# A change to a kernel

A Trainium2 kernel in raw Bass. Each change is traced through the code before it is run; then its result is given, and at the end why.

## The inputs

From the reference program:

~~~python
kernel_name = 'mk_conv_preact_d2_conv_nchw768_r2_ae757d'
~~~

The reference program's inputs, by name, type and shape:

~~~text
x: float32 [8, 384, 32, 32]
L0_conv_w_qkv: float32 [1152, 384]
L0_conv_w_proj: float32 [384, 384]
L0_conv_b_proj: float32 [384]
L1_conv_proj_w: float32 [384, 384, 3, 3]
L1_conv_proj_b: float32 [384]
L1_conv_off_w: float32 [18, 384, 3, 3]
L1_conv_off_b: float32 [18]
L1_conv_mask_w: float32 [9, 384, 3, 3]
L1_conv_mask_b: float32 [9]
L1_conv_gamma: float32 [384]
L1_conv_beta: float32 [384]
~~~

## The kernel

This version passes the check below. Parts that the changes do not touch are left out, as marked.

~~~python
import concourse.bass as bass
from concourse import mybir
from contextlib import ExitStack
import numpy as np
BATCH, CH, HW, PIX = 8, 384, 32, 1024
PART = 128
CT = CH // PART
HEADS, HD = 8, 48
PAIRS = HEADS // 2
HEAD_B = 64
PAIR_ROWS = HEAD_B + HD
QK_COLS = PAIR_ROWS + 1
GN_GROUPS = 32
GN_EPS, BN_EPS = 1e-5, 1e-5
TAPS, KX, KY = 9, 3, 3
MAX_OFF = HW // 4
NEAR_OFF = 3
OFF_CH = 3 * TAPS
LO_ROW, GRID_ROW = 32, 64
ONES_ROW = GRID_ROW + 2 * TAPS
CONV_TILES = PART // LO_ROW
HALF = 512
QT = PIX // PART
TILE_ROWS = HW // QT
VCOL = 2 * HD + 1
SCALE = HD ** -0.5
W_SCALE = 256.0
W_UN = 1.0 / W_SCALE
MAX_ROW, MAX_UNIT = HD, 16.0
P_BUFS, LAG = 4, 3
PAD = HW + 2
STEPS = HEADS * QT
UNITS = 2 * TAPS
BOX_R, BOX_C = 8, 16
BOX_Y, BOX_X = HW // BOX_R, HW // BOX_C
BOXES = BOX_Y * BOX_X
HALF_ROWS = HALF // HW
UNIT_COUNT = 8
HX_COLS = 400
CONVS = 3 * CT * CT
M_COLS = 1120
def unit(u):
    half, tap = divmod(u, TAPS)
    return (half,) + divmod(tap, KY)
def column_window(u, g, reach):
    kx = unit(u)[1]
    return max(0, BOX_C * g + 1 - kx - reach), min(HW, BOX_C * (g + 1) + 1 - kx + reach)
def row_windows(u, reach):
    half, _, ky = unit(u)
    base = half * HALF_ROWS
    rows = [(r, max(0, BOX_R * r + 1 - ky - reach - base), min(HALF_ROWS, BOX_R * (r + 1) + 1 - ky + reach - base))
            for r in range(BOX_Y)]
    return [(r, lo, hi) for r, lo, hi in rows if lo < hi]
# ... lines 54 to 57 left out
        rows = row_windows(u, reach)
# ... lines 59 to 74 left out
def per_unit(reach):
    return 4 if reach == NEAR_OFF else 8
def ring(reach):
    return 4 if reach == NEAR_OFF else 2
def weight(reach):
    return UNIT_COUNT // per_unit(reach)
def ahead(u, c, reach):
    return divmod(u * per_unit(reach) + c + ring(reach), per_unit(reach))
GROUPS_AT, SHIFT_AT = 18, 20
STATS_AT = {4 + 2 * n: n for n in range(2 * CT)}
NORM_AT = {24: 0, 32: 1, 40: 2}
TRANSPOSE_AT = {38: ("oT", 0, 0), 39: ("oT", 0, 1), 54: ("oT", 1, 0), 55: ("oT", 1, 1), 61: ("oT", 2, 0)}
BIAS_AT = {12: (0,), 13: (1,), 14: (2,)}
Y_AT, Y_STATS_AT = TAPS + 1, TAPS + 2
READERS = {"v": "AD", "qk": "AD", "max": "D", "maxT": "A", "gn": "D", "oT": "AD", "proj": "D", "comb": "AD",
           "pos": "A", "mask": "D", "reach": "D", "hx": "A", "hy": "D"}
QK = [("qk", i, w, h) for i in range(PAIRS) for w in range(2) for h in range(2)]
MAXIMA = [("max", i, n) for i in range(PAIRS) for n in range(4 * QT)]
DRAIN = QK[0:LAG + 1]
GN_FILL = QK[LAG + 1:LAG + 3]
POS_FILL = [("v", n) for n in range(6)]
HX_FILL = [("v", 6), ("v", 7)]
def slot_fills():
    samples, convs, maxima, made = [[] for _ in range(UNITS)], [[] for _ in range(UNITS)], list(MAXIMA), list(QK[LAG + 3:])
    convs[0] = made[:2]
    made = made[2:]
    due = []
    for u in range(1, UNITS):
        samples[u], maxima = maxima[:4], maxima[4:]
        convs[u], due = due, []
        convs[u] += made[:2]
        made = made[2:]
        count = 2 if u < 5 else 4
        convs[u] += maxima[:count]
        maxima = maxima[count:]
        due = [("maxT", n[1]) for n in samples[u] + convs[u] if n[0] == "max" and n[2] == 4 * QT - 1]
    if maxima or made or due != [("maxT", PAIRS - 1)]:
        raise ValueError("all chunks must have a slot")
    return samples, convs
SAMPLE_FILL, CONV_FILL = slot_fills()
def beside(u, start):
    fills = CONV_FILL[u] if start else []
    if u + 2 >= UNITS:
        return fills
    return [("pos", u + 2)] + fills[:1] + [("mask", u + 2)] + fills[1:]
def spots(n):
    return ([2, 6] + [13 + 13 * k // max(1, n - 2) for k in range(n - 2)])[:n]
def step_chunks(s, start):
    out = [TRANSPOSE_AT[s]] if s in TRANSPOSE_AT else []
    return out + ([("gn", 0)] if start and s == GROUPS_AT else [])
def with_readers(names):
    return [(n, READERS[n[0]], 1) for n in names]
def start_chunks():
    out = [("gn", 0)] + [("v", n) for n in range(QT)] + QK[0:4]
    for i in range(PAIRS):
        for k in range(4):
            out += MAXIMA[(4 * i + k) * QT:(4 * i + k + 1) * QT]
            if i + 1 < PAIRS:
                out.append(QK[4 * (i + 1) + k])
        out.append(("maxT", i))
    return with_readers(out)
def batch_chunks(start):
    out = sum((step_chunks(s, start) for s in range(STEPS)), [])
    out += (DRAIN if start else []) + [("oT", CT - 1, 1)]
    out += [("proj", t, h) for t in range(CT) for h in range(2)]
    out += (GN_FILL[:1] if start else []) + [("gn", 1)] + (GN_FILL[1:] if start else [])
    fill = POS_FILL if start else [None] * len(POS_FILL)
    out += [fill[0], ("comb",), fill[1], fill[2], ("pos", 0), ("mask", 0), fill[3], ("reach",), fill[4], ("pos", 1),
            fill[5], ("mask", 1)]
    return with_readers([n for n in out if n])
# ... lines 145 to 162 left out
START = start_chunks()
BEFORE_TAPS, LAST_BEFORE = batch_chunks(True), batch_chunks(False)
if (len(BEFORE_TAPS) + len(tap_chunks(NEAR_OFF, True))) % 2:
    BEFORE_TAPS = [(("pass", ""), "", 1)] + BEFORE_TAPS
PER_BATCH = BEFORE_TAPS + tap_chunks(NEAR_OFF, True)
def reads(chunks, who):
    return sum(w for _, r, w in chunks if (r != "" if who == "F" else who in r))
class Section:
    def __init__(self, chunks, before, batch=0):
        self.chunks, self.follows, self.start = chunks, bool(before), len(before)
        self.index = {n: g for g, (n, _, _) in enumerate(chunks)}
        self.base = {w: batch * reads(PER_BATCH, w) + reads(before, w) for w in "FAD"}
    def at(self, name, who):
        return self.base[who] + reads(self.chunks[:self.index[name] + 1], who)
    def bank(self, name):
        return (self.start + self.index[name]) % 2
    def replaced(self, name):
        g = self.index[name] - 2
        if g >= 0:
            return [(w, self.base[w] + reads(self.chunks[:g + 1], w)) for w in self.chunks[g][1]]
        return [(w, self.base[w]) for w in "AD"] if self.follows else []
def start_section():
    return Section(START, [])
def before_taps(b, final=False):
    return Section(LAST_BEFORE if final else BEFORE_TAPS, START, b)
def tap_section(b, reach, final=False):
    return Section(tap_chunks(reach, not final), START + (LAST_BEFORE if final else BEFORE_TAPS), b)
for _final in (False, True):
# ... lines 191 to 193 left out
DVE_STEPS = [s for s in range(STEPS) if s % 2 == 0]
POOL_STEPS = [s for s in range(STEPS) if s not in DVE_STEPS]
START_LINKS, BATCH_LINKS = 3, 19
GN_LINKS = 3
PER_M = UNITS * UNIT_COUNT
PER_P = UNITS * CT
PER_HATS, PER_SPLIT_HATS = UNITS, UNITS - 1
BOTH = HEAD_B + OFF_CH
def build(nc, x, wqk, wv, wp, wd, wc, bias_p, bias_c, bias_d, gamma, beta, c16, grid, c32, out, x1_d, y_d):
    fp32, fp16, bf16 = mybir.dt.float32, mybir.dt.float16, mybir.dt.bfloat16
    ALU, ACT, AX = mybir.AluOpType, mybir.ActivationFunctionType, mybir.AxisListType
    ctx = ExitStack()
    with ctx:
        def sb(name, shape, dt):
            return ctx.enter_context(nc.sbuf_tensor(name, shape, dt))
        def sem(name):
            return ctx.enter_context(nc.semaphore(name))
        X1 = sb("X1", [128, CT, PIX], fp32)
        XA = sb("XA", [128, CT, 2, PIX], fp16)
        XB = sb("XB", [128, 2, CT, PIX], fp16)
        XP = sb("XP", [128, 2, CT, PAD, PAD], fp16)
        QK4 = sb("QK4", [128, 4, PAIRS, PIX], fp16)
        QH, QL, KH, KL = [QK4[:, n, :, :] for n in range(4)]
        VS = sb("VS", [128, QT, HEADS, VCOL + 1], fp16)
        P32 = sb("P32", [128, P_BUFS, PIX], fp32)
        PL = sb("PL", [128, P_BUFS, PIX], fp16)
        TAPW = CT * CH
        WALL = sb("WALL", [128, (2 * TAPS + 2) * TAPW], fp16)
        WQK = sb("WQK", [128, 2, CT, 2 * PAIRS, QK_COLS], fp16)
        WP = sb("WP", [128, 2, CT, CH], fp16)
        WC = sb("WC", [128, CT * TAPS, 2 * OFF_CH], fp16)
        SEL = sb("SEL", [128, 2 * TAPS + BOX_Y + BOX_X + 1, 128], fp16)
        C32 = sb("C32", [128, 128 + 128 + HEAD_B + 6], fp32)
        BIAS = sb("BIAS", [128, 4, CT], fp32)
        CBIAS = sb("CBIAS", [128, 2], fp32)
        MXP = sb("MXP", [128, 2, 2 * QT, 2], fp32)
        MX = sb("MX", [128, 2 * QT], fp32)
        MR = sb("MR", [2 * QT, 128], fp16)
        ORS = sb("ORS", [128, QT], fp32)
        ST6 = sb("ST6", [128, 6, 6], fp32)
        MV = sb("MV", [128, 2], fp32)
        GM = sb("GM", [128, 8], fp32)
        BST = sb("BST", [128, CT, 2 * BATCH, 6], fp32)
        BMV = sb("BMV", [128, CT, 2], fp32)
        BSC = sb("BSC", [128, 4, CT], fp32)
        POSS = sb("POSS", [128, PIX], fp16)
        RMX = sb("RMX", [128, 1], fp32)
        FAR = sb("FAR", [1, 2], mybir.dt.int32)
        FMX = sb("FMX", [1, 2], fp32)
        XR = XA[:, :, :, :].rearrange("p t a n -> p (t a n)").bitcast(fp32).rearrange("p (t n) -> p t n", t=CT)
        XN = P32[:, 0:CT, :]
        CV = P32[:, CT, :]
        TV = P32[:, CT, :]
        PHL = P32[:, 0:CT, :].bitcast(fp16).rearrange("p t n -> p (t n)") \
            .rearrange("p (b a t n) -> p b a t n", b=2, a=2, t=CT)
        PLF = PL[:, :, :].rearrange("p a n -> p (a n)")
        HX = PLF[:, 0:8 * HX_COLS].bitcast(fp32).rearrange("p (b g n) -> p b g n", b=2, g=BOX_X)
        H16 = PLF[:, 8 * HX_COLS:8 * HX_COLS + HALF]
        HL = sb("HL", [128, 2, HALF], fp16)
        XT = XB[:, :, :, :].rearrange("p a t n -> p (a t n)").rearrange("p (a j c) -> p a j c", a=2, j=BOXES)
        ON = XP[:, :, :, :, :].rearrange("p a t h w -> p (a t h w)")[:, 0:2 * CT * PIX].bitcast(fp32) \
            .rearrange("p (q c) -> p q c", q=QT)
        YS = XP[:, :, :, :, :].rearrange("p a t h w -> p (a t h w)")[:, 0:2 * CT * PIX].bitcast(fp32) \
# ... lines 257 to 259 left out
        CLIP, MSK = M32[0:BOTH, 0:HALF], M32[0:BOTH, HALF:2 * HALF]
        MHL = sb("MHL", [128, 2, M_COLS], fp16)
        WDH, WDL, WVO = 0, TAPS * TAPW, 2 * TAPS * TAPW
        SELP, SELM, SELY, SELX, ZERO = 0, TAPS, 2 * TAPS, 2 * TAPS + BOX_Y, 2 * TAPS + BOX_Y + BOX_X
        IDENT, GMAT, CMB, COL = C32[:, 0:128], C32[:, 128:256], C32[:, 256:256 + HEAD_B], 256 + HEAD_B
        IS_POS, IS_MASK, NEG_POS, IS_LO, MHALF, MAX_UNITS = [C32[:, COL + n:COL + n + 1] for n in range(6)]
        G = [ctx.enter_context(nc.psum_tensor(f"G{n}", [128, HALF], fp32)) for n in range(2)]
        R6 = ctx.enter_context(nc.psum_tensor("R6", [128, 6, HALF], fp32))
        ST = [R6[:, 2 * n:2 * n + 2, :].rearrange("p a n -> p (a n)") for n in range(2)]
        O = [R6[:, 4 + n, 0:QT * (HD + 1)].rearrange("p (q d) -> p q d", q=QT) for n in range(2)]
# ... lines 270 to 277 left out
        chunk_full = sem("chunk_full")
        act_read = sem("act_read")
# ... lines 280 to 286 left out
        xa_high = sem("xa_high")
        xn_ready = sem("xn_ready")
        conv_full = sem("conv_full")
        conv_read = sem("conv_read")
        x_split = sem("x_split")
        x_biased = sem("x_biased")
        xph_ready = sem("xph_ready")
        xpl_ready = sem("xpl_ready")
        max_ready = sem("max_ready")
        maxrow_in = sem("maxrow_in")
        scores_full = sem("scores_full")
        p_exp = sem("p_exp")
        p_low_dve = sem("p_low_dve")
        p_low_pool = sem("p_low_pool")
        pv_done = sem("pv_done")
        o_norm = sem("o_norm")
        x1_out = sem("x1_out")
        mask_ready = sem("mask_ready")
        pos_ready = sem("pos_ready")
# ... lines 306 to 343 left out
        START_PIECES = CT + 1
# ... lines 345 to 347 left out
        def staged(n, k):
            src, cols, dst = pieces[n]
            s = stage[n % 3][:, 0:cols]
            if len(dst) == 2:
                return s.rearrange("p (m a d) -> p m a d", a=2, d=HD)[:, :, k, :]
            if dst[0][0].shape[1:] != s.shape[1:]:
                return s.rearrange("p (m d) -> p m d", d=OFF_CH)
            return s
        NP = len(pieces)
        QKF = QK4[:, :, :, :].rearrange("p a i n -> p (a i n)")
# ... lines 358 to 360 left out
        XS = len(x_ring)
        FINAL = [BATCH - 1] + list(range(BATCH - 1))
        def YF(k):
            if k % 4 == 0:
                return YS[:, :, :].rearrange("p t n -> p (t n)")
            return WALL[:, (k % 4 - 1) * 2 * CT * PIX:k % 4 * 2 * CT * PIX].bitcast(fp32)
        def XF(k):
            return x_ring[k % XS]
        X1F, YSF = x_ring[0], YS[:, :, :].rearrange("p t n -> p (t n)")
        SELF = SEL[:, :, :].rearrange("p a n -> p (a n)")
        START_NAMES = [n for n, _, _ in START]
        def cols_of(h):
            return slice(h * HALF, (h + 1) * HALF)
        def high_view(s):
            return P32[:, s % P_BUFS, :].bitcast(bf16).rearrange("p (n two) -> p n two", two=2)[:, :, 1]
        def slot(u, c, reach):
            size = M_COLS // ring(reach)
            return (u * per_unit(reach) + c) % ring(reach) * size
        def in_boxes(a):
            return a.rearrange("p (g y x) -> p g y x", g=BOX_X, x=BOX_C)
        def inside(a):
            return a[:, 1:HW + 1, 1:HW + 1].rearrange("p y (g x) -> p g y x", g=BOX_X)
        def tap_sections(eng, b, final):
            near, far = [tap_section(b, reach, final) for reach in (NEAR_OFF, MAX_OFF)]
            near.base = far.base = {w: eng.snap(v) for w, v in near.base.items()}
            return {NEAR_OFF: near, MAX_OFF: far}
        def by_reach(eng, far, taps):
            with eng.If(far < 1):
                taps(NEAR_OFF)
            with eng.Else():
                taps(MAX_OFF)
        block = ctx.enter_context(nc.Block())
        @block.sync
        def _(sp):
            def load_x(b):
                sp.dma_start(X1F, x[bass.ds(b, 1), :, :].rearrange("a p n -> (a p) n")).then_inc(x_in, 16)
            def load_next(b):
                sp.dma_start(XR.rearrange("p t n -> p (t n)"),
                             x[bass.ds(b, 1), :, :].rearrange("a p n -> (a p) n")).then_inc(xa_in, 16)
            def maxima_row(i):
                for hd in range(2):
                    sp.dma_start(QH[hd * HEAD_B + MAX_ROW:hd * HEAD_B + MAX_ROW + 1, i, :],
                                 MR[hd * QT:(hd + 1) * QT, :]).then_inc(maxrow_in, 16)
            def load_piece(n):
                if n >= 3:
                    sp.wait_ge(w_low, n - 2)
                sp.dma_start(stage[n % 3][:, 0:pieces[n][1]], pieces[n][0]).then_inc(stage_in[n % 3], 16)
# ... lines 408 to 422 left out
            def x1_done(b, final):
                sp.wait_ge(dve_read, before_taps(b, final).at(("proj", CT - 1, 1), "D"))
            for i in range(PAIRS):
                sp.wait_ge(act_read, start_section().at(("maxT", i), "A"))
                maxima_row(i)
            if BATCH > 1:
                with sp.Fori(0, BATCH - 1) as b:
# ... lines 430 to 435 left out
                    for i in range(PAIRS):
                        sp.wait_ge(act_read, tap_section(b, NEAR_OFF).at(("maxT", i), "A"))
                        maxima_row(i)
            x1_done(BATCH - 1, True)
# ... lines 440 to 452 left out
        def _(pool):
            XPV = XP[:, :, :, :, :].rearrange("p a t h w -> p (a t) h w")
            def group_rstd(count):
                pool.wait_ge(gn_var, count)
                pool.tensor_tensor(GM[:, 4:5], GM[:, 3:4], MHALF, ALU.pow).then_inc(gn_rstd, 1)
            wqk_cols = WQK[:, :, :, :, :].rearrange("p a t m n -> p (a t m) n")
            pool.memset(wqk_cols[:, :, HD:HEAD_B], 0.0)
            pool.memset(wqk_cols[:, :, PAIR_ROWS:QK_COLS], 0.0)
            pool.memset(POSS[:, :], 0.0)
            pool.memset(CBIAS[:, :], 0.0)
            pool.memset(RMX[:, :], 0.0)
            pool.memset(VS[:, :, :, 2 * HD:2 * HD + 1], 1.0).then_inc(cleared, 1)
            pool.memset(FMX[:, :], 0.0).then_inc(y_out, 16)
            pool.wait_ge(consts_in, 16 * 9)
            group_rstd(1)
            def batch(b, final):
                for s in POOL_STEPS:
                    pool.wait_ge(p_exp, b * STEPS + s + 1)
                    pool.tensor_tensor(PL[:, s % P_BUFS, :], P32[:, s % P_BUFS, :], high_view(s),
                                       ALU.subtract).then_inc(p_low_pool, 1)
                    if not final and s == GROUPS_AT + 1:
                        group_rstd(b * 2 + 2)
                pool.wait_ge(chunk_full, before_taps(b, final).at(("oT", CT - 1, 1), "F"))
                zeros = SEL[:, ZERO, 0:PAD].unsqueeze(1).to_broadcast([128, 2 * CT, PAD])
                pool.tensor_tensor(XPV[:, :, 0, :], zeros, zeros, ALU.add)
# ... lines 478 to 482 left out
                def hat_halves(u, split_0, read_count):
                    v, low = TV[:, cols_of(u % 2)], H16
                    pool.wait_ge(dve_read, read_count)
                    pool.tensor_tensor(low, v, IS_LO.to_broadcast([128, HALF]), ALU.mult).then_inc(hats_scaled, 1)
                    pool.wait_ge(hats_scaled, split_0 + u)
                    pool.tensor_tensor(HL[:, u % 2, :], v, low, ALU.subtract).then_inc(hl_ready, 1)
# ... lines 489 to 497 left out
                    def split_m(u, c):
                        o, cols = slot(u, c, reach), made(u, reach)[c][4]
                        pool.wait_ge(m_high, m_0 + (u * per_unit(reach) + c + 1) * weight(reach))
                        pool.tensor_tensor(MHL[:, 1, o:o + cols], M32[:, o:o + cols], MHL[:, 0, o:o + cols],
                                           ALU.subtract).then_inc(m_low, weight(reach))
# ... lines 503 to 527 left out
        def _(act):
            def chunk(sec, name):
                act.wait_ge(chunk_full, sec.at(name, "F"))
                return G[sec.bank(name)]
            def split_piece(n):
                act.wait_ge(stage_in[n % 3], 16 * (n // 3 + 1))
                for k, (hi, lo) in enumerate(pieces[n][2]):
                    last = act.activation(hi, staged(n, k), ACT.Copy, scale=W_SCALE)
                last.then_inc(w_high, 1)
            def next_halves(t, b):
                if t > 0:
                    act.wait_ge(x_split, b * CT + t)
                act.activation(XF32, XR[:, t, :], ACT.Identity, bias=GM[:, 5:6],
                               scale=GM[:, 4:5]).then_inc(xa_norm, 1)
                act.wait_ge(xa_norm, b * CT + t + 1)
                act.activation(XA[:, t, 0, :], XF32, ACT.Copy).then_inc(xa_high, 1)
            def bias_residual(t):
                act.activation(X1[:, t, :], X1[:, t, :], ACT.Identity, bias=BIAS[:, 0, t:t + 1]).then_inc(x_biased, 1)
            def read_chunk(name, sec, b):
                if name[0] == "v":
                    act.activation(VS[:, name[1], :, HD:2 * HD],
                                   chunk(sec, name)[:, 0:CH].rearrange("p (h d) -> p h d", d=HD),
                                   ACT.Copy, scale=W_UN).then_inc(act_read, 1)
                if name[0] == "qk":
                    _, i, w, h = name
                    ps = chunk(sec, name)
                    if w == 0:
                        act.activation(QH[0:PAIR_ROWS, i, cols_of(h)], ps[0:PAIR_ROWS, :], ACT.Copy,
                                       scale=W_UN).then_inc(act_read, 1)
                    else:
                        act.activation(KH[0:QK_COLS, i, cols_of(h)], ps[0:QK_COLS, :], ACT.Identity,
                                       bias=MAX_UNITS[0:QK_COLS, :], scale=W_UN).then_inc(act_read, 1)
                if name[0] == "oT":
                    act.activation(XB[:, 0, name[1], cols_of(name[2])], chunk(sec, name)[:, :],
                                   ACT.Copy).then_inc(act_read, 1)
                if name[0] == "maxT":
                    ps = chunk(sec, name)
                    if not (isinstance(b, int) and b == 0 and name[1] == 0):
                        act.wait_ge(maxrow_in, b * 32 * PAIRS + 32 * name[1])
                    act.activation(MR[:, :], ps[0:2 * QT, 0:128], ACT.Copy,
                                   scale=-1.0 / MAX_UNIT).then_inc(act_read, 1)
            act.wait_ge(cleared, 1)
            for n in range(START_PIECES):
                split_piece(n)
            act.wait_ge(consts_in, 16 * 9)
            act.wait_ge(half_bias, 1)
            act.wait_ge(gn_shift, 1)
            for t in range(CT):
                next_halves(t, 0)
            act.wait_ge(x_in, 16)
            for t in range(CT):
                bias_residual(t)
            sec, n = start_section(), START_PIECES
            for name in START_NAMES:
                read_chunk(name, sec, 0)
                if name[0] in ("v", "qk") and n < NP:
                    split_piece(n)
                    n += 1
            def batch(b, final):
                sec = before_taps(b, final)
                for s in range(STEPS):
                    act.wait_ge(scores_full, b * STEPS + s + 1)
                    if s >= P_BUFS:
                        act.wait_ge(pv_done, b * STEPS + s - P_BUFS + 1)
                    act.activation(P32[:, s % P_BUFS, :], ST[s % 2], ACT.Exp, scale=SCALE).then_inc(p_exp, 1)
# ... lines 593 to 606 left out
                for t in range(CT):
# ... lines 608 to 610 left out
                    act.wait_ge(xn_ready, b * 3 + t + 1)
                    act.activation(inside(XP[:, 0, t]), in_boxes(XN[:, t, :]), ACT.Copy).then_inc(xph_ready, 1)
                    if t == 0 and not final:
                        read_chunk(GN_FILL[1], sec, b + 1)
                for t in range(CT):
                    act.wait_ge(xt_full, b * CT + t + 1)
                    for k in range(2):
                        act.activation(XT[:, 0, 4 * k:4 * k + 4, t * 128:(t + 1) * 128],
                                       R6[:, t % 2 * 2 + k, :].rearrange("p (j c) -> p j c", j=4),
                                       ACT.Copy).then_inc(xt_high, 1)
                for h in range(2):
                    act.wait_ge(conv_full, b * 2 + h + 1)
                    act.activation(CV[:, cols_of(h)], R6[:, 4 + h, :], ACT.Copy).then_inc(conv_read, 1)
                if not final:
                    read_chunk(POS_FILL[0], sec, b + 1)
                act.wait_ge(dve_read, sec.at(("comb",), "D"))
                act.activation(MSK, chunk(sec, ("comb",))[0:BOTH, :], ACT.Tanh, bias=CBIAS[0:BOTH, 1:2],
                               scale=0.5).then_inc(act_read, 1)
                def hats(ps, u, read_count):
                    v = TV[:, cols_of(u % 2)]
                    act.activation(v, ps[:, :], ACT.Abs, bias=NEG_POS).then_inc(act_read, 1)
                    act.wait_ge(act_read, read_count)
                    act.activation(v, v, ACT.Relu, bias=1.0, scale=-1.0).then_inc(hat_ready, 1)
                for u in range(2):
# ... lines 635 to 647 left out
                def y_out_of_psum(half):
                    act.wait_ge(y_full, b * 2 + half + 1)
                    for t in (0, 2):
                        act.activation(YS[:, t, cols_of(half)], R6[:, CT + t, :], ACT.Identity,
                                       bias=BIAS[:, 1, t:t + 1], scale=W_UN).then_inc(y_act, 1)
                def taps(reach):
                    sec = secs[reach]
                    def x_hats(u, g):
                        x0, x1 = column_window(u, g, reach)
                        cols = HALF_ROWS * (x1 - x0)
                        act.activation(HX[:, u % 2, g, 0:cols], chunk(sec, ("hx", u, g))[:, 0:cols],
                                       ACT.Copy).then_inc(act_read, 1)
                    def m_halves(u, c):
                        o, cols = slot(u, c, reach), made(u, reach)[c][4]
                        n = u * per_unit(reach) + c
                        if n >= ring(reach):
                            act.wait_ge(sampled, m_0 + (n - ring(reach) + 1) * weight(reach))
                        act.wait_ge(dve_read, sec.at(("hy", u, c), "D"))
                        act.activation(MHL[:, 0, o:o + cols], M32[:, o:o + cols],
                                       ACT.Copy).then_inc(m_high, weight(reach))
                    for g in range(BOX_X):
                        x_hats(0, g)
# ... lines 670 to 675 left out
                    for u in range(UNITS):
# ... lines 677 to 685 left out
                        for t in range(CT):
                            act.activation(PHL[:, u % 2, 0, t, :], R6[:, t, :], ACT.Copy).then_inc(p_hi, 1)
                        for name in beside(u, not final):
                            if name[0] == "pos":
                                ps = chunk(sec, name)
                                if u == 0:
                                    act.wait_ge(first_hats, hats_0)
                                else:
                                    act.wait_ge(hl_ready, split_0 + u)
                                hats(ps, u + 2, sec.at(name, "A"))
                            else:
                                read_chunk(name, sec, b + 1)
                        if not final:
                            if u in BIAS_AT and BIAS_AT[u][0] == 0:
                                act.wait_ge(x_in, b * 16 + 32)
                            for t in BIAS_AT.get(u, ()):
                                bias_residual(t)
                by_reach(act, far, taps)
                sec = secs[NEAR_OFF]
                y_out_of_psum(1)
                if final:
                    return
# ... lines 708 to 723 left out
        def _(dve):
            chained = [0, 0]
            def chain_from(base):
                chained[:] = [base, 0]
            def link(ins):
                chained[1] += 1
                ins.then_inc(dve_chain, 1)
                dve.wait_ge(dve_chain, chained[0] + chained[1])
            def expect(name, count):
                if chained[1] != count:
                    raise ValueError(f"{name} is {chained[1]}")
            def chunk(sec, name):
                dve.wait_ge(chunk_full, sec.at(name, "F"))
                return G[sec.bank(name)]
            def split_piece(n):
                dve.wait_ge(w_high, n + 1)
                for k, (hi, lo) in enumerate(pieces[n][2]):
                    last = dve.scalar_tensor_tensor(lo, staged(n, k), W_SCALE, hi, ALU.mult, ALU.subtract)
                last.then_inc(w_low, 1)
            def half_stats(n, tile):
                t, h = divmod(n, 2)
                return dve.bn_stats(ST6[:, n, :], tile[:, t, cols_of(h)])
            def partition_stats(last):
                link(last)
                dve.memset(GM[:, 6:7], 0.0)
                link(dve.bn_aggr(MV[:, :], ST6[:, :, :].rearrange("p a s -> p (a s)")))
                dve.scalar_tensor_tensor(MV[:, 1:2], MV[:, 0:1], MV[:, 0:1], MV[:, 1:2],
                                         ALU.mult, ALU.add).then_inc(gn_stats, 1)
            def group_var(name, sec):
                dve.tensor_copy(GM[:, 0:2], chunk(sec, name)[:, 0:2]).then_inc(dve_read, 1)
                dve.wait_ge(dve_read, sec.at(name, "D"))
                link(dve.scalar_tensor_tensor(GM[:, 2:3], GM[:, 0:1], GM[:, 0:1], GM[:, 1:2],
                                              ALU.mult, ALU.subtract))
                dve.tensor_scalar(GM[:, 3:4], GM[:, 2:3], -1.0, GN_EPS, ALU.mult, ALU.add).then_inc(gn_var, 1)
            def group_shift(count):
                dve.wait_ge(gn_rstd, count)
                dve.scalar_tensor_tensor(GM[:, 5:6], GM[:, 0:1], -1.0, GM[:, 4:5],
                                         ALU.mult, ALU.mult).then_inc(gn_shift, 1)
            def next_lower(t, b):
                dve.wait_ge(xa_high, b * CT + t + 1)
                dve.tensor_tensor(XA[:, t, 1, :], XF32, XA[:, t, 0, :], ALU.subtract).then_inc(x_split, 1)
            def read_chunk(name, sec, b):
                if name[0] == "gn":
                    group_var(name, sec)
                if name[0] == "v":
                    ps = chunk(sec, name)
                    dve.wait_ge(act_read, sec.at(name, "A"))
                    dve.scalar_tensor_tensor(VS[:, name[1], :, 0:HD], ps[:, 0:CH].rearrange("p (h d) -> p h d", d=HD),
                                             W_UN, VS[:, name[1], :, HD:2 * HD],
                                             ALU.mult, ALU.subtract).then_inc(dve_read, 1)
                if name[0] == "qk":
                    _, i, w, h = name
                    ps = chunk(sec, name)
                    dve.wait_ge(act_read, sec.at(name, "A"))
                    dve.scalar_tensor_tensor((QL, KL)[w][0:PAIR_ROWS, i, cols_of(h)], ps[0:PAIR_ROWS, :], W_UN,
                                             (QH, KH)[w][0:PAIR_ROWS, i, cols_of(h)],
                                             ALU.mult, ALU.subtract).then_inc(dve_read, 1)
                if name[0] == "oT":
                    _, t, h = name
                    ps = chunk(sec, name)
                    dve.wait_ge(act_read, sec.at(name, "A"))
                    dve.tensor_tensor(XB[:, 1, t, cols_of(h)], ps[:, :], XB[:, 0, t, cols_of(h)],
                                      ALU.subtract).then_inc(dve_read, 1)
                if name[0] == "max":
                    n = name[2]
                    dve.reduce_max(MXP[:, name[1] % 2, n // 2, n % 2:n % 2 + 1], chunk(sec, name)[:, :], AX.X).then_inc(dve_read, 1)
                    if n == 4 * QT - 1:
                        dve.wait_ge(dve_read, sec.at(name, "D"))
                        dve.reduce_max(MX[:, :], MXP[:, name[1] % 2, :, :], AX.X).then_inc(max_ready, 1)
# ... lines 793 to 813 left out
            def batch(b, final):
# ... lines 815 to 884 left out
                if not final:
                    read_chunk(POS_FILL[1], sec, b + 1)
                dve.wait_ge(act_read, sec.at(("comb",), "A"))
                link(dve.scalar_tensor_tensor(CLIP, MSK, IS_MASK[0:BOTH, :], CLIP, ALU.mult, ALU.add))
                def position_halves(h):
                    half, cols = CLIP[h * HEAD_B:h * HEAD_B + OFF_CH, :], cols_of(h)
                    link(dve.tensor_copy(POSS[0:OFF_CH, cols], half))
                    dve.tensor_tensor(POSS[LO_ROW:LO_ROW + OFF_CH, cols], half, POSS[0:OFF_CH, cols],
                                      ALU.subtract).then_inc(pos_ready, 1)
                def mask_hats(ps, u, hat_count):
                    v = TV[:, cols_of(u % 2)]
                    dve.wait_ge(hat_ready, hat_count)
                    dve.tensor_tensor(v, ps[:, :], v, ALU.mult).then_inc(dve_read, 1)
# ... lines 898 to 900 left out
                dve.tensor_reduce(RMX[0:BOTH, :], CLIP, AX.X, ALU.max,
                                  apply_absolute_value=True).then_inc(rows_max, 1)
                position_halves(1)
                name = ("mask", 0)
                mask_hats(chunk(sec, name), 0, b * PER_HATS + 1)
                dve.wait_ge(dve_read, sec.at(name, "D"))
                link(dve.tensor_tensor(H16, TV[:, cols_of(0)], IS_LO.to_broadcast([128, HALF]), ALU.mult))
                dve.tensor_tensor(HL[:, 0, :], TV[:, cols_of(0)], H16, ALU.subtract).then_inc(first_hats, 1)
                if not final:
                    read_chunk(POS_FILL[3], sec, b + 1)
# ... lines 911 to 924 left out
                def y_out_of_psum(half):
                    dve.wait_ge(y_full, b * 2 + half + 1)
                    dve.tensor_scalar(YS[:, 1, cols_of(half)], R6[:, CT + 1, :], W_UN, BIAS[:, 1, 1:2],
                                      ALU.mult, ALU.add).then_inc(y_dve, 1)
                def y_half_stats(half):
                    dve.wait_ge(y_act, b * 4 + 2 * half + 2)
                    dve.wait_ge(y_dve, b * 2 + half + 1)
                    for t in range(CT):
                        last = dve.bn_stats(BST[:, t, bass.ds(b * 2 + half, 1), :].rearrange("p a s -> p (a s)"),
                                            YS[:, t, cols_of(half)])
                    return last
                def taps(reach):
                    sec = secs[reach]
                    def products_of_hats(u, c):
                        g, x0, x1, segs, _ = made(u, reach)[c]
                        n, o = u * per_unit(reach) + c, slot(u, c, reach)
                        if n >= ring(reach):
                            dve.wait_ge(m_low, m_0 + (n - ring(reach) + 1) * weight(reach))
                        ps = chunk(sec, ("hy", u, c))
                        dve.wait_ge(act_read, sec.at(("hx", u, g), "A"))
                        for _, lo, hi, at in segs:
                            cols = (hi - lo) * (x1 - x0)
                            last = dve.tensor_tensor(M32[:, o + at:o + at + cols], ps[:, at:at + cols],
                                                     HX[:, u % 2, g, lo * (x1 - x0):hi * (x1 - x0)], ALU.mult)
                        last.then_inc(dve_read, weight(reach))
# ... lines 950 to 1001 left out
        def _(pe):
            def bank(sec, name):
                for w, count in sec.replaced(name):
                    pe.wait_ge(count_of[w], count)
                return G[sec.bank(name)]
            def products(out, operands):
                for n, (l, r) in enumerate(operands):
                    last = pe.matmul(out, l, r, start=(n == 0), stop=(n == len(operands) - 1))
                return last
            def group_mean(name, sec, count):
                pe.wait_ge(gn_stats, count)
                pe.matmul(bank(sec, name)[:, 0:2], GMAT, MV[:, :], start=True, stop=True).then_inc(chunk_full, 1)
            def fill_chunk(name, sec, b):
                if name in (("v", 0), ("qk", 0, 0, 0)):
# ... lines 1016 to 1018 left out
                if name[0] == "v":
# ... lines 1020 to 1022 left out
                    products(bank(sec, name)[:, 0:CH],
                             [(XA[:, t, xp_, n * 128:(n + 1) * 128], v_w[wp_][:, t, :])
                              for t in range(CT) for xp_, wp_ in ((0, 0), (0, 1), (1, 0))]).then_inc(chunk_full, 1)
                if name[0] == "qk":
                    _, i, w, h = name
                    products(bank(sec, name)[0:QK_COLS, :],
                             [(WQK[:, wp_, t, 2 * i + w, :], XA[:, t, xp_, cols_of(h)])
                              for t in range(CT) for wp_, xp_ in ((0, 0), (0, 1), (1, 0))]).then_inc(chunk_full, 1)
                if name[0] == "max":
                    _, i, n = name
                    hd, q, h = n // (2 * QT), n // 2 % QT, n % 2
                    r = hd * HEAD_B
                    if n == 0:
                        made = sec.at(("qk", i, 1, 1), "A") if ("qk", i, 1, 1) in sec.index else sec.base["A"]
                        pe.wait_ge(act_read, made)
                    pe.matmul(bank(sec, name)[:, :], QH[r:r + HD, i, q * 128:(q + 1) * 128],
                              KH[r:r + HD, i, cols_of(h)], start=True, stop=True).then_inc(chunk_full, 1)
                if name[0] == "oT":
                    _, t, h = name
                    last_head = ((t + 1) * 128 - 1) // HD
                    pe.wait_ge(o_norm, b * 2 * PAIRS + last_head // 2 * 2 + h + 1)
                    out = bank(sec, name)
                    for q in range(4):
                        last = pe.transpose(out[:, q * 128:(q + 1) * 128], ON[:, 4 * h + q, t * 128:(t + 1) * 128],
                                            IDENT)
                    last.then_inc(chunk_full, 1)
                if name[0] == "maxT":
                    pe.wait_ge(max_ready, b * PAIRS + name[1] + 1)
                    pe.transpose(bank(sec, name)[0:2 * QT, 0:128], MX[:, :], IDENT).then_inc(chunk_full, 1)
            pe.wait_ge(cleared, 1)
            pe.wait_ge(w_low, START_PIECES)
# ... lines 1054 to 1060 left out
            def batch(b, final):
                sec = before_taps(b, final)
                def scores(s):
                    i, s16 = divmod(s, 2 * QT)
                    h, kt = divmod(s16, QT)
                    if s16 == 0:
                        pe.wait_ge(maxrow_in, b * 32 * PAIRS + 32 * (i + 1))
                    if s >= 2:
                        pe.wait_ge(p_exp, b * STEPS + s - 1)
# ... lines 1070 to 1076 left out
                def pv(s):
                    block, kt = divmod(s, QT)
                    if s in POOL_STEPS:
                        pe.wait_ge(p_low_pool, b * len(POOL_STEPS) + POOL_STEPS.index(s) + 1)
                    else:
                        pe.wait_ge(p_low_dve, b * len(DVE_STEPS) + DVE_STEPS.index(s) + 1)
                    if kt == 0 and block > 1:
                        pe.wait_ge(o_norm, b * 2 * PAIRS + block - 1)
                    for n in range(QT):
                        hd, q = divmod(n, 4)
# ... lines 1087 to 1111 left out
                for t in range(CT):
                    for h in range(2):
                        products(bank(sec, ("proj", t, h))[:, :],
                                 [(WP[:, wp_, k, t * 128:(t + 1) * 128], XB[:, xp_, k, cols_of(h)])
                                  for k in range(CT) for wp_, xp_ in ((0, 0), (0, 1), (1, 0))]).then_inc(chunk_full, 1)
                if not final:
                    fill_chunk(GN_FILL[0], sec, b + 1)
# ... lines 1119 to 1123 left out
                def transposed(t):
                    pe.wait_ge(xn_ready, b * 3 + t + 1)
                    if t == 2:
                        pe.wait_ge(xt_low, b * 2 * CT + 2)
                    for j in range(BOXES):
                        last = pe.transpose(R6[:, t % 2 * 2 + j // 4, j % 4 * 128:(j % 4 + 1) * 128],
                                            XN[:, t, j * 128:(j + 1) * 128], IDENT)
                    last.then_inc(xt_full, 1)
# ... lines 1132 to 1153 left out
                for h, (lo, hi) in enumerate(((0, HEAD_B), (HEAD_B, BOTH))):
                    pe.wait_ge(conv_read, b * 2 + h + 1)
                    last = pe.matmul(out[lo:hi, :], CMB[:, 0:hi - lo], CV[:, cols_of(h)], start=True, stop=True)
                last.then_inc(chunk_full, 1)
                def hat_positions(sec, u):
                    half = unit(u)[0]
                    pe.wait_ge(pos_ready, b * 2 + half + 1)
                    pe.matmul(bank(sec, ("pos", u))[:, :], SEL[:, SELP + u % TAPS, :], POSS[:, cols_of(half)],
                              start=True, stop=True).then_inc(chunk_full, 1)
                def hat_masks(sec, u):
                    pe.matmul(bank(sec, ("mask", u))[:, :], SEL[:, SELM + u % TAPS, :], POSS[:, cols_of(unit(u)[0])],
                              start=True, stop=True).then_inc(chunk_full, 1)
                if not final:
                    for name in POS_FILL[1:3]:
# ... lines 1168 to 1172 left out
                pe.wait_ge(rows_max, b + 1)
                pe.transpose(bank(sec, ("reach",))[0:1, 0:128], RMX[:, :], IDENT).then_inc(chunk_full, 1)
                if not final:
                    fill_chunk(POS_FILL[4], sec, b + 1)
# ... lines 1177 to 1185 left out
                def taps(reach):
                    sec = secs[reach]
                    def window(u, rows, x0, x1):
                        return HL[:, u % 2, :].rearrange("p (r c) -> p r c", c=HW)[:, rows, x0:x1]
                    def x_hats(u, g):
                        x0, x1 = column_window(u, g, reach)
                        if g == 0:
                            if u == 0:
                                pe.wait_ge(first_hats, hats_0)
                            else:
                                pe.wait_ge(hl_ready, split_0 + u)
                        pe.matmul(bank(sec, ("hx", u, g))[:, 0:HALF_ROWS * (x1 - x0)], SEL[:, SELX + g, :],
                                  window(u, slice(0, HALF_ROWS), x0, x1), start=True, stop=True).then_inc(chunk_full, 1)
                    def y_hats(u, c):
                        g, x0, x1, segs, _ = made(u, reach)[c]
                        out = bank(sec, ("hy", u, c))
                        for n, (r, lo, hi, at) in enumerate(segs):
                            last = pe.matmul(out[:, at:at + (hi - lo) * (x1 - x0)], SEL[:, SELY + r, :],
                                             window(u, slice(lo, hi), x0, x1), start=(n == 0),
                                             stop=(n == len(segs) - 1), skip_group_check=True)
                        last.then_inc(chunk_full, weight(reach))
                    def sample(u, c, x_part, m_part):
                        g, x0, x1, segs, _ = made(u, reach)[c]
                        o = slot(u, c, reach)
                        for r, lo, hi, at in segs:
                            for t in range(CT):
                                out = R6[:, t, :].rearrange("p (r c) -> p r c", c=HW)[:, lo:hi, x0:x1]
                                last = pe.matmul(out, XT[:, x_part, g * BOX_Y + r, t * 128:(t + 1) * 128],
                                                 MHL[:, m_part, o + at:o + at + (hi - lo) * (x1 - x0)],
                                                 start=(c == 0 and (x_part, m_part) == (0, 0) and at == 0),
                                                 stop=False, skip_group_check=True)
                        return last
# ... lines 1218 to 1326 left out
def kernel(x, L0_conv_w_qkv, L0_conv_w_proj, L0_conv_b_proj, L1_conv_proj_w, L1_conv_proj_b, L1_conv_off_w,
# ... lines 1328 to 1347 left out
        "bias_c": np.concatenate([off_b, mask_b])[:, None],
        "bias_d": per_channel(L1_conv_proj_b),
        "gamma": per_channel(L1_conv_gamma),
        "beta": per_channel(L1_conv_beta),
        "c16": c16,
        "grid": grid,
        "c32": c32,
    }
    arrays = {k: np.ascontiguousarray(v) for k, v in arrays.items()}
    nc = bacc.Bacc("TRN2", target_bir_lowering=False, num_devices=1)
    args = [nc.dram_tensor(k, v.shape, mybir.dt.from_np(v.dtype), kind="ExternalInput").ap() for k, v in arrays.items()]
    shape = [BATCH, PART, CT * PIX]
    out = nc.dram_tensor("out", shape, mybir.dt.float32, kind="ExternalOutput").ap()
    x1_d = nc.dram_tensor("x1_scratch", shape, mybir.dt.float32, kind="Internal").ap()
    y_d = nc.dram_tensor("y_scratch", shape, mybir.dt.float32, kind="Internal").ap()
    build(nc, *args, out, x1_d, y_d)
    r = run_bass_kernel_spmd(nc, [arrays], core_ids=[0])
    return r.results[0]["out"].reshape(BATCH, CH, HW, HW)
~~~

## The check

Each version is built for the chip and then run in the instruction-level simulator with its race detector on. The run must end, and the outputs must be finite and agree with the reference within bounds. A version can fail by a data race, a semaphore race, a deadlock, NaN or inf, wrong values, a read of memory that it has not written, or a refusal by the build. The simulator fills memory that was never written with NaN and refuses most reads of bytes that still belong to an earlier tile. The race detector takes semaphore waits and drains, with what follows from them, as order. Queue order serves between TensorE's matmuls and transposes, except in the row-tile case below; on another engine it does not order a compute instruction's write after an earlier compute instruction's read, whatever the distance. It also counts as data races, when nothing orders them, two engines on one PSUM bank and 32-partition quadrant, reads included; two matmuls from different row tiles of one tiling mode into one bank and quadrant; and two Pool instructions in which different Q7 cores both read or both write the same 16 partitions, the cores being counted from each operand's start partition. A wait on an engine's compute instruction covers its earlier compute instructions. Most reads of SBUF or PSUM bytes last written under another tensor's name are refused, padding included.

## Change 1, to the kernel above

~~~diff
--- before.py
+++ after.py
@@ -112,6 +112,8 @@
         raise ValueError("all chunks must have a slot")
     return samples, convs
 SAMPLE_FILL, CONV_FILL = slot_fills()
+LAST_MAX = [u for i in range(2) for u in range(UNITS) if MAXIMA[(i + 1) * 4 * QT - 1] in SAMPLE_FILL[u] + CONV_FILL[u]]
+ALONE_AT = {1: 1, LAST_MAX[0]: 2, LAST_MAX[1]: 3}
 def beside(u, start):
     fills = CONV_FILL[u] if start else []
     if u + 2 >= UNITS:
@@ -214,6 +216,7 @@
         XP = sb("XP", [128, 2, CT, PAD, PAD], fp16)
         QK4 = sb("QK4", [128, 4, PAIRS, PIX], fp16)
         QH, QL, KH, KL = [QK4[:, n, :, :] for n in range(4)]
+        QZ = sb("QZ", [128, 2, 2, PIX], fp16)
         VS = sb("VS", [128, QT, HEADS, VCOL + 1], fp16)
         P32 = sb("P32", [128, P_BUFS, PIX], fp32)
         PL = sb("PL", [128, P_BUFS, PIX], fp16)
@@ -293,6 +296,7 @@
         xph_ready = sem("xph_ready")
         xpl_ready = sem("xpl_ready")
         max_ready = sem("max_ready")
+        q_alone = sem("q_alone")
         maxrow_in = sem("maxrow_in")
         scores_full = sem("scores_full")
         p_exp = sem("p_exp")
@@ -459,6 +463,7 @@
             pool.memset(wqk_cols[:, :, HD:HEAD_B], 0.0)
             pool.memset(wqk_cols[:, :, PAIR_ROWS:QK_COLS], 0.0)
             pool.memset(POSS[:, :], 0.0)
+            pool.memset(QZ[:, :, :, :], 0.0)
             pool.memset(CBIAS[:, :], 0.0)
             pool.memset(RMX[:, :], 0.0)
             pool.memset(VS[:, :, :, 2 * HD:2 * HD + 1], 1.0).then_inc(cleared, 1)
@@ -566,6 +571,14 @@
                         act.wait_ge(maxrow_in, b * 32 * PAIRS + 32 * name[1])
                     act.activation(MR[:, :], ps[0:2 * QT, 0:128], ACT.Copy,
                                    scale=-1.0 / MAX_UNIT).then_inc(act_read, 1)
+            def heads_alone(sec, i, b):
+                if ("max", i - 2, 4 * QT - 1) in sec.index:
+                    act.wait_ge(chunk_full, sec.at(("max", i - 2, 4 * QT - 1), "F"))
+                if ("qk", i, 0, 1) in sec.index:
+                    act.wait_ge(act_read, sec.at(("qk", i, 0, 1), "A"))
+                for hd in range(2):
+                    rows = slice(hd * HEAD_B, hd * HEAD_B + HD)
+                    act.activation(QZ[rows, i % 2, hd, :], QH[rows, i, :], ACT.Copy).then_inc(q_alone, 1)
             act.wait_ge(cleared, 1)
             for n in range(START_PIECES):
                 split_piece(n)
@@ -580,6 +593,10 @@
             sec, n = start_section(), START_PIECES
             for name in START_NAMES:
                 read_chunk(name, sec, 0)
+                if name in (("qk", 0, 1, 1), ("qk", 1, 1, 1)):
+                    heads_alone(sec, name[1], 0)
+                if name[0] == "maxT" and name[1] + 2 < PAIRS:
+                    heads_alone(sec, name[1] + 2, 0)
                 if name[0] in ("v", "qk") and n < NP:
                     split_piece(n)
                     n += 1
@@ -618,6 +635,8 @@
                         act.activation(XT[:, 0, 4 * k:4 * k + 4, t * 128:(t + 1) * 128],
                                        R6[:, t % 2 * 2 + k, :].rearrange("p (j c) -> p j c", j=4),
                                        ACT.Copy).then_inc(xt_high, 1)
+                if not final:
+                    heads_alone(sec, 0, b + 1)
                 for h in range(2):
                     act.wait_ge(conv_full, b * 2 + h + 1)
                     act.activation(CV[:, cols_of(h)], R6[:, 4 + h, :], ACT.Copy).then_inc(conv_read, 1)
@@ -695,6 +714,8 @@
                                 hats(ps, u + 2, sec.at(name, "A"))
                             else:
                                 read_chunk(name, sec, b + 1)
+                        if not final and u in ALONE_AT:
+                            heads_alone(sec, ALONE_AT[u], b + 1)
                         if not final:
                             if u in BIAS_AT and BIAS_AT[u][0] == 0:
                                 act.wait_ge(x_in, b * 16 + 32)
@@ -1031,12 +1052,12 @@
                 if name[0] == "max":
                     _, i, n = name
                     hd, q, h = n // (2 * QT), n // 2 % QT, n % 2
-                    r = hd * HEAD_B
                     if n == 0:
                         made = sec.at(("qk", i, 1, 1), "A") if ("qk", i, 1, 1) in sec.index else sec.base["A"]
                         pe.wait_ge(act_read, made)
-                    pe.matmul(bank(sec, name)[:, :], QH[r:r + HD, i, q * 128:(q + 1) * 128],
-                              KH[r:r + HD, i, cols_of(h)], start=True, stop=True).then_inc(chunk_full, 1)
+                        pe.wait_ge(q_alone, b * 2 * PAIRS + 2 * i + 2)
+                    pe.matmul(bank(sec, name)[:, :], QZ[0:PAIR_ROWS, i % 2, hd, q * 128:(q + 1) * 128],
+                              KH[0:PAIR_ROWS, i, cols_of(h)], start=True, stop=True).then_inc(chunk_full, 1)
                 if name[0] == "oT":
                     _, t, h = name
                     last_head = ((t + 1) * 128 - 1) // HD
@@ -1354,7 +1375,7 @@
         "c32": c32,
     }
     arrays = {k: np.ascontiguousarray(v) for k, v in arrays.items()}
-    nc = bacc.Bacc("TRN2", target_bir_lowering=False, num_devices=1)
+    nc = bacc.Bacc("TRN2", target_bir_lowering=False, num_devices=1, dynamic_dma_scratch_size=8192)
     args = [nc.dram_tensor(k, v.shape, mybir.dt.from_np(v.dtype), kind="ExternalInput").ap() for k, v in arrays.items()]
     shape = [BATCH, PART, CT * PIX]
     out = nc.dram_tensor("out", shape, mybir.dt.float32, kind="ExternalOutput").ap()
~~~

### Trace

1. The hunks, in order.
   - Module level: `LAST_MAX` and `ALONE_AT` choose tap slots for new work.
   - `QZ`, SBUF [128, 2, 2, 1024] fp16, indexed by pair parity and head.
   - Semaphore `q_alone`.
   - Pool: a memset of `QZ` ahead of the memset that increments `cleared`.
   - ACT: `heads_alone(sec, i, b)` copies rows 0:48 and 64:112 of `QH[.., i, ..]` into `QZ[.., i % 2, hd, ..]`.
   - ACT start loop: calls after ("qk",0,1,1), after ("qk",1,1,1), and after maxT 0 and maxT 1 for pairs 2 and 3.
   - ACT batch: a call for pair 0 after the XT copies.
   - ACT taps: calls at the slots of `ALONE_AT`.
   - PE "max": a wait on `q_alone`, then one matmul over 112 rows from `QZ` and `KH`, replacing a 48-row matmul.
   - `Bacc`: `dynamic_dma_scratch_size=8192`.

2. Space. `QZ` takes 2·2·1024·2 = 8192 bytes per partition. The Trainium skill gives the DMA-descriptor scratch as 16 KiB per partition, carved out of 224 KiB. If the new argument sets that scratch to 8192 bytes, 16384 − 8192 = 8192 bytes come back, so the net growth is 0. The scratch holds SWDGE descriptor rings, and the printed DMAs are issued from `sp`. No refusal is shown here.

3. `ALONE_AT`. In `slot_fills`, slots u = 1..4 take 4 + 2 = 6 maxima each, 24 in all, and u = 5 takes 8, which are 24..31. `MAXIMA[31]` is therefore at u = 5. Slots 6..9 take 32 more, so `MAXIMA[63]` is at u = 9. This gives {1: 1, 5: 2, 9: 3} with three distinct keys.

4. Are all bytes of the new matmul written? The Pool zeroes all of `QZ`, and ACT does `act.wait_ge(cleared, 1)` before any copy; the later `cleared` memset covers the earlier ones. Rows 48:64 of `QZ` stay 0. `KH` rows 0:112 come from the activation on `KH[0:QK_COLS, ...]`, with `QK_COLS` = 113, so rows 48:64 there are finite. For head 0 the other head's rows in `QZ` are 0, and for head 1 likewise, so the product equals the old one. Copies start at partitions 0 and 64 and go SBUF to SBUF on ACT, which is legal. The matmul has K = 112, M = 128, N = 512 and fills one bank.

5. Does the maxima DMA collide with the copy? `maxima_row` writes rows 48 and 112 of `QH`. The copy reads 0:48 and 64:112, which are disjoint from both.

6. `q_alone` values. Each call adds 2, so a batch of maxima adds 8. PE waits for `b * 8 + 2 * i + 2`, which in the start section is 2, 4, 6 and 8 for pairs 0..3. ACT alone increments it, in pair order, so the numbers agree provided each call is reached.

7. Start section: can each call be reached? `start_chunks` emits ("gn",0), then v 0..7, then `QK[0:4]`, which is pair 0. For i = 0 it emits 8 maxima then `QK[4]`, 8 then `QK[5]`, 8 then `QK[6]`, 8 then `QK[7]`, then ("maxT",0). `QK` has four entries per pair, so `QK[4..7]` is pair 1. Pair 2, `QK[8..11]`, is emitted inside i = 1, after ("maxT",0). Pair 3 is emitted inside i = 2, after ("maxT",1).

8. `act_read` is counted by hand with base 0 ("gn" is "D", "max" is "D").
   - v gives 8.
   - Pair 0 gives 12.
   - Pair 1 gives 16.
   - ("maxT",0) gives 17.
   - ("qk",2,0,0) is 18 and ("qk",2,0,1) is 19.

9. The first two calls. After ("qk",0,1,1), pair 0 waits for `sec.at(("qk",0,0,1),"A")` = 10 while ACT has issued 12 increments. After ("qk",1,1,1), pair 1 waits for 14 with 16 issued. Both waits concern earlier ACT instructions and end; they also serve the same-engine read of `QH`. `("max", -2, 31)` and `("max", -1, 31)` are absent from the index, so nothing is awaited for slot reuse, and nothing has yet read those slots.

10. The call after maxT 0. The loop reads `if name[0] == "maxT" and name[1] + 2 < PAIRS: heads_alone(sec, name[1] + 2, 0)`, so i = 2. The first condition, ("max",0,31), is in the index; its `chunk_full` wait is met because maxT 0 comes later on PE and has been read. The second condition, `("qk", 2, 0, 1) in sec.index`, is true, since `start_section()` holds all of `START`. ACT then waits for `act_read` ≥ 19.

11. Can anything raise `act_read` from 17 to 19? The increments printed are the `.then_inc(act_read, 1)` of ACT's own activations. The ones that make 18 and 19 are `read_chunk` of ("qk",2,0,0) and ("qk",2,0,1), which stand later in the same `for name in START_NAMES` loop. A wait blocks ACT's in-order stream, so those activations are never issued. Sync, Pool, DVE and PE show no increment of this semaphore in the printed code, and every threshold computed from `at` treats it as exactly ACT's reads.

12. Do the other engines only pause? PE proceeds through pair 1's first 8 maxima (q_alone = 4 is reached) and fills ("qk",2,0,0), which needs ACT's read before its bank is reused two chunks later. `replaced` makes PE wait for that "A" count, 18, so PE stops too. DVE waits for `act_read` on ("qk",2,0,0). The sync engine waits for ("maxT",1). All stay blocked, whatever the timing.

13. Batch path, briefly. `DRAIN` is `QK[0:4]` and precedes the pair 0 call. In the tap slots, `made` begins at `QK[6]`: u = 0 takes `QK[6]` and `QK[7]`, u = 1 takes pair 2's w = 0 halves, and u = 3 takes pair 3's. Pair 2's call at u = 5 and pair 3's at u = 9 come after their data, and after maxima 31 and 63 are issued. For pair 1 at u = 1 the index lacks ("qk",1,0,1), so no own wait is made for data read as `GN_FILL`; the lines between are partly left out. The fault of step 11 occurs before any of this, and steps 7 and 13 differ exactly in the order of qk against maxT.

14. Weighing. Space, legality, coverage and values close. The start section makes ACT wait on its own future increment: 19 wanted, 17 attainable. This is certain on every schedule and happens before the first batch. The forecast is that the run stops without progress, with ACT in `heads_alone(sec, 2, 0)`.

Verdict before the run: it deadlocks (chance of passing: 3 in 100).

### Result

The version deadlocked.

~~~text
DeadlockException: Deadlock detected!
simulate(): machine quiescent with 21 timeline(s) still parked — deadlock:
  core 0 I-13341: parked on SemWait { wait: SyncWait { sync_type: semaphore, id: 111, ant_name: Some("act_read"), wait_mode: sem_ge_imm, wait_value: Some(18), wait_reg: None }, receive_overhead_ns: 12 }
  core 0 I-207: parked on SemWait { wait: SyncWait { sync_type: semaphore, id: 131, ant_name: Some("p_exp"), wait_mode: sem_ge_reg, wait_value: None, wait_reg: Some("Pool_tmp_204") }, receive_overhead_ns: 35 }
  core 0 I-2278: parked on SemWait { wait: SyncWait { sync_type: semaphore, id: 111, ant_name: Some("act_read"), wait_mode: sem_ge_imm, wait_value: Some(19), wait_reg: None }, receive_overhead_ns: 8 }
  core 0 I-6891: parked on SemWait { wait: SyncWait { sync_type: semaphore, id: 111, ant_name: Some("act_read"), wait_mode: sem_ge_imm, wait_value: Some(18), wait_reg: None }, receive_overhead_ns: 7 }
[cut]
~~~

## Trying a fix

Steps 10 and 11 found this fault. The message's `act_read` wait for 19 is the one in `heads_alone(sec, 2, 0)`; both waits for 18 are readers of ("qk",2,0,0). The ("maxT",1) call repeats the slip. A repair must call each pair after its qk reads. The message is cut.

~~~diff
--- before.py
+++ after.py
@@ -594,8 +594,6 @@
             for name in START_NAMES:
                 read_chunk(name, sec, 0)
-                if name in (("qk", 0, 1, 1), ("qk", 1, 1, 1)):
+                if name[0] == "qk" and name[2:] == (1, 1):
                     heads_alone(sec, name[1], 0)
-                if name[0] == "maxT" and name[1] + 2 < PAIRS:
-                    heads_alone(sec, name[1] + 2, 0)
                 if name[0] in ("v", "qk") and n < NP:
                     split_piece(n)
~~~

ACT has issued increments 21 and 26 when pairs 2 and 3 wait for 19 and 24. Maxima 31 of pairs 0 and 1 precede these calls on PE, so slot reuse is awaited without a cycle. `q_alone` still reaches 2, 4, 6, 8 in pair order, before each pair's first maximum. The remaining risk is the tap path, first reached now: the waits at u = 5 and u = 9 sit beside partly omitted PE and DVE ordering. Chance of passing: 86 in 100.

The patched version passed the check.

The pass confirms that the start calls end, and the check found no second fault behind them on the tap path that its inputs took; the printed text does not show which branch of `by_reach` that was, and the patched version was not run on a chip. The patch cures the fault, adds no wait and gives up no part of the change. "both waits for 18 are readers of ("qk",2,0,0)" is false of PE: by step 12 DVE reads that chunk, while PE waits to reuse its bank. No other printed call needs mending.

## Why change 1 failed

The rule comes from the code: an engine cannot pass a wait whose increments stand later in its own program. Before the change ACT's start loop awaited only other engines' semaphores, and PE read `QH` directly after its own wait on ACT's reads. A chip would hang too; the Trainium skill's page on hangs lists unsatisfiable semaphore waits as a cause.

The trace in hindsight. The forecast was right. Steps 10 and 11 decided it, and they hold. Step 12's account of the other engines agrees with the timelines parked on `act_read`. The pass of the patched version, which keeps the rest of the change, settles for the simulator the doubts on space in step 2 (conditional on what the scratch argument does), on coverage in step 4, and on the batch calls in step 13. Steps 4 and 13 leaned partly on left-out lines: the constant behind `MAX_UNITS`, and the code between the `GN_FILL` read and the taps.

To carry over. When a helper that waits on an engine's own counter is called from that engine's loop, compute the awaited count and the count already issued at each call site, for every index the call takes; here pairs 0 and 1 were safe and pairs 2 and 3 were not.
